# A change to a kernel

A Trainium2 kernel in Tile for eight cores. Each change is traced through the code before it is run; then its result is given, and at the end why.

## The inputs

From the reference program:

~~~python
kernel_name = 'mk_xattn_seq_d1_seqx_r2_4a6faf'
~~~

The reference program's inputs, by name, type and shape, before any split over the cores:

~~~text
x: bfloat16 [2, 2048, 512]
ctx_1024: bfloat16 [2, 77, 512]
L0_xattn_enc_in_w: bfloat16 [1536, 512]
L0_xattn_enc_in_b: bfloat16 [1536]
L0_xattn_enc_out_w: bfloat16 [512, 512]
L0_xattn_enc_out_b: bfloat16 [512]
L0_xattn_enc_ff1_w: bfloat16 [2048, 512]
L0_xattn_enc_ff1_b: bfloat16 [2048]
L0_xattn_enc_ff2_w: bfloat16 [512, 2048]
L0_xattn_enc_ff2_b: bfloat16 [512]
L0_xattn_enc_n1_s: bfloat16 [512]
L0_xattn_enc_n1_b: bfloat16 [512]
L0_xattn_enc_n2_s: bfloat16 [512]
L0_xattn_enc_n2_b: bfloat16 [512]
L0_xattn_enc_rel: bfloat16 [256, 16]
L0_xattn_dec_sa_in_w: bfloat16 [1536, 512]
L0_xattn_dec_sa_in_b: bfloat16 [1536]
L0_xattn_dec_sa_out_w: bfloat16 [512, 512]
L0_xattn_dec_sa_out_b: bfloat16 [512]
L0_xattn_dec_ca_in_w: bfloat16 [1536, 512]
L0_xattn_dec_ca_in_b: bfloat16 [1536]
L0_xattn_dec_ca_out_w: bfloat16 [512, 512]
L0_xattn_dec_ca_out_b: bfloat16 [512]
L0_xattn_dec_ff1_w: bfloat16 [2048, 512]
L0_xattn_dec_ff1_b: bfloat16 [2048]
L0_xattn_dec_ff2_w: bfloat16 [512, 2048]
L0_xattn_dec_ff2_b: bfloat16 [512]
L0_xattn_dec_n1_s: bfloat16 [512]
L0_xattn_dec_n1_b: bfloat16 [512]
L0_xattn_dec_n2_s: bfloat16 [512]
L0_xattn_dec_n2_b: bfloat16 [512]
L0_xattn_dec_n3_s: bfloat16 [512]
L0_xattn_dec_n3_b: bfloat16 [512]
L0_xattn_dec_rel_self: bfloat16 [256, 16]
L0_xattn_dec_rel_cross: bfloat16 [256, 16]
~~~

## The kernel

This version passes the check below. Parts that the changes do not touch are left out, as marked.

~~~python
import concourse.bass as bass
import concourse.tile as tile
from concourse import mybir
from concourse.masks import make_identity
BF = mybir.dt.bfloat16
F32 = mybir.dt.float32
AF = mybir.ActivationFunctionType
ALU = mybir.AluOpType
GROUPS = [list(range(8))]
D, H, T, NCTX = 512, 16, 2048, 77
EPS = 1e-6
SCALE = 32.0 ** -0.5
PRE = "L0_xattn_"
def input_shard_spec():
    all8 = ("core_a", "core_b", "hbm")
    return {
        PRE + "enc_ff1_w": (all8, None),
        PRE + "enc_ff1_b": (all8,),
        PRE + "enc_ff2_w": (all8, None),
        PRE + "enc_ff2_b": (all8,),
        PRE + "enc_rel": (None, all8),
        PRE + "dec_ff1_w": (all8, None),
        PRE + "dec_ff1_b": (all8,),
        PRE + "dec_ff2_w": (None, all8),
        PRE + "dec_sa_out_w": (all8, None),
        PRE + "dec_ca_out_w": (all8, None),
    }
def kernel(tc, ins, outs):
    with (
        tc.sbuf_pool(name="const", bufs=1) as cp,
        tc.sbuf_pool(name="work", bufs=2) as wp,
        tc.psum_pool(name="psum", bufs=1) as pp,
        tc.tile_pool(name="dram", bufs=1, space=bass.MemoryType.DRAM) as dp,
    ):
        with tc.manual_schedule():
            _emit(tc, ins, outs, cp, wp, pp, dp)
def _emit(tc, ins, outs, cp, wp, pp, dp):
    nc = tc.nc
    W = {k[len(PRE):]: v for k, v in ins.items() if k.startswith(PRE)}
    x, ctx, out = ins["x"], ins["ctx_1024"], outs[0]
    mm, act, dve, pool = nc.tensor.matmul, nc.scalar, nc.vector, nc.gpsimd
    psp = nc.sync.partition_id()
    pga = nc.gpsimd.partition_id()
    def ct(name, shape, dt=BF):
        return cp.tile(shape, dt, name=name)
    def wt(name, shape, dt=BF, bufs=None):
        return wp.tile(shape, dt, name=name, tag=name, bufs=bufs)
    epg = tc.sbuf_pool(name="enc", bufs=1)
    ep = epg.__enter__()
    late = {}
    def et(name, shape, dt=BF, bufs=None, tag=None):
        return ep.tile(shape, dt, name=name, tag=tag or name, bufs=bufs)
    def qt(name, shape, dt=BF, bufs=2):
        return late["p"].tile(shape, dt, name=name, tag=name, bufs=bufs)
    def pm(name="m"):
        return pp.tile([128, 512], F32, name=name, tag="m", bufs=2)
    def pmb(name="mb"):
        return pp.tile([128, 1024], BF, name=name, tag="m", bufs=2)
    ident = ct("ident", [128, 128])
    make_identity(nc, ident[:])
    anti = ct("anti", [128, 128])
    pool.memset(anti[:], 0.0)
    pool.affine_select(
        out=anti[:], in_=anti[:], compare_op=ALU.not_equal, fill=1.0, base=-127, pattern=[[1, 128]], channel_multiplier=1
    )
    ones = ct("ones", [128, 32])
    dve.memset(ones[:], 1.0)
    wz = ct("wz", [128, 512])
    dve.memset(wz[:], 0.0)
    def warm(n):
        ps = pm()
        for _ in range(n):
            mm(ps[:], lhsT=wz[:, 0:128], rhs=wz[:], start=True, stop=True)
    mhalf = ct("mhalf", [128, 8], F32)
    dve.memset(mhalf[:], -0.5)
    smr = ct("smr", [128, 9], F32)
    sml = ct("sml", [128, 16], F32)
    dve.memset(smr[:], 0.0)
    dve.memset(sml[:], 0.0)
    vraw = [ct(f"vraw{k}", [128, 128]) for k in range(2)]
    vTf = [ct(f"vTf{k}", [128, 128], F32) for k in range(2)]
    vTb = [ct(f"vTb{k}", [128, 128]) for k in range(2)]
    for k in range(2):
# ... lines 84 to 86 left out
    def vec(eng, name, src, n, k=1):
        c0 = ncol[k]
        ncol[k] += n
        col[name] = (k, c0)
        eng.dma_start(out=vraw[k][c0:c0 + n, 0:src.shape[-1]], in_=src)
    def rows(ap):
        return ap.rearrange("(c p) -> c p", p=128)
    xs = et("xs", [128, 4, D], BF, 1)
    def load_x():
        for b in range(2):
            nc.sync.dma_start(
                out=xs[:, 2 * b:2 * b + 2, :], in_=x[b][bass.ds(psp * 256, 256), :].rearrange("(t p) d -> p t d", p=128)
            )
# ... lines 100 to 109 left out
    vec(nc.scalar, "n1b", rows(W["dec_n1_b"][:]), 4, 0)
    act.preload_act_table_set("natural_log_exp_and_others")
    vec(nc.sync, "sab", W["dec_sa_in_b"][:].rearrange("(t r) -> t r", t=3)[:, bass.ds((psp // 2) * 128, 128)], 3, 0)
    wsn = et("wsn", [128, 3, D])
# ... lines 114 to 125 left out
    def loads_vec():
        vec(nc.gpsimd, "eb", W["enc_in_b"][:].rearrange("(t r) -> t r", t=3)[:, bass.ds(pga * 64, 64)], 3)
        nc.gpsimd.dma_start(out=ebv[:], in_=W["enc_in_b"][bass.ds(pga * 64 + 1024, 64)].partition_broadcast(NCTX))
        for nm, src in (
            ("en1s", "enc_n1_s"), ("en1b", "enc_n1_b"), ("en2s", "enc_n2_s"), ("en2b", "enc_n2_b"),
            ("n2s", "dec_n2_s"), ("n2b", "dec_n2_b"), ("n3s", "dec_n3_s"), ("n3b", "dec_n3_b"),
        ):
            vec(nc.gpsimd, nm, rows(W[src][:]), 4)
        vec(nc.gpsimd, "ef1b", rows(W["enc_ff1_b"][:]), 2)
        vec(nc.gpsimd, "ef2b", W["enc_ff2_b"][:].unsqueeze(0), 1)
        vec(nc.gpsimd, "cab", rows(W["dec_ca_in_b"][:]), 12)
        vec(nc.gpsimd, "f1b", rows(W["dec_ff1_b"][:]), 2)
    def load_enc():
        nc.sync.dma_start(out=cx[:], in_=ctx[:, :, :].rearrange("b k d -> k b d"))
        nc.sync.dma_start(
            out=wen[:], in_=W["enc_in_w"][:, :].rearrange("(t r) d -> r t d", t=3)[bass.ds(psp * 64, 64)]
        )
    def load_xr(j):
        for b in range(2):
            nc.sync.dma_start(out=xr[j][64 * b:64 * b + 64, :], in_=x[b][bass.ds(psp * 64 + 512 * j, 64), :])
    def bcast(name, src, n=128, mk=ct):
        t = mk(name, [n, D])
        nc.gpsimd.dma_start(out=t[:], in_=src.partition_broadcast(n))
        return t
    def tr_load(name, src, mk=ct):
        r, c = src.shape
        t = mk(name, [128, c // 128, r])
        nc.sync.dma_start_transpose(out=t[:], in_=src)
        return t
    def vec_transpose(k):
        ps = pmb()
        nc.tensor.transpose(ps[:, 0:128], vraw[k][:], ident[:])
        dve.tensor_copy(vTf[k][:], ps[:, 0:128])
        dve.tensor_copy(vTb[k][:], ps[:, 0:128])
    def V(name, c=0, n=1):
        k, c0 = col[name]
        return vTf[k][:, c0 + c:c0 + c + n]
    def Vb(name, c=0, n=1):
        k, c0 = col[name]
        return vTb[k][:, c0 + c:c0 + c + n]
    def ln_stats(srcs, name, bufs=None, fast=False):
        n = len(srcs)
        p = srcs[0].shape[0]
        mv = wt(name + "mv", [128, n, 2], F32, bufs)
        for i, s in enumerate(srcs):
            st = wt(name + "st", [128, 6], F32, bufs)
            dve.bn_stats(out=st[0:p, :], in_=s)
            dve.bn_aggr(out=mv[0:p, i, :], in_=st[0:p, :])
        rs = wt(name + "rs", [128, n], F32, bufs)
        ve = wt(name + "ve", [128, n], F32, bufs)
        dve.tensor_scalar(ve[0:p, :], mv[0:p, :, 1], EPS, None, ALU.add)
        if fast:
            act.activation(ve[0:p, :], ve[0:p, :], AF.Ln)
            act.activation(rs[0:p, :], ve[0:p, :], AF.Exp, scale=-0.5)
        else:
            pool.tensor_tensor(rs[0:p, :], ve[0:p, :], mhalf[0:p, 0:n], ALU.pow)
        return mv, rs
    def ln_apply(dst, src, mv, rs, i):
        p = src.shape[0]
        dve.tensor_scalar(dst, src, mv[0:p, i, 0:1], rs[0:p, i:i + 1], ALU.subtract, ALU.mult)
    def ln_apply_act(dst, src, mv, rs, i, name):
        p = src.shape[0]
        nb = wt(name + "nb", [128, 1], F32, 4)
        dve.scalar_tensor_tensor(
            out=nb[0:p, :], in0=mv[0:p, i, 0:1], scalar=-1.0, in1=rs[0:p, i:i + 1], op0=ALU.mult, op1=ALU.mult
        )
        act.activation(dst, src, AF.Identity, bias=nb[0:p, 0:1], scale=rs[0:p, i:i + 1])
    wsr = et("wsr", [128, 4, 384])
    wsf = ct("wsf", [128, 4, 384])
    sbias = ct("sbias", [128, 2], F32)
    svb = ct("svb", [128, 128], F32)
    def self_weights():
        for c in range(4):
            ps = pmb()
            for t in range(3):
                nc.tensor.transpose(ps[:, t * 128:(t + 1) * 128], wsn[:, t, c * 128:(c + 1) * 128], ident[:])
            act.activation(wsr[:, c, :], ps[:, 0:384], AF.Copy)
            dve.tensor_scalar(wsf[:, c, :], wsr[:, c, :], V("n1s", c), None, ALU.mult)
    def self_bias():
        for t in range(2):
            ps = pm()
            for c in range(4):
                mm(ps[:, 0:1], lhsT=wsr[:, c, t * 128:(t + 1) * 128], rhs=Vb("n1b", c), start=c == 0, stop=c == 3)
            dve.tensor_scalar(sbias[:, t:t + 1], ps[:, 0:1], V("sab", t), None, ALU.add)
    def self_vbias():
        n1bb = et("n1bb", [128, 4, 128])
        pool.tensor_copy(n1bb[:], Vb("n1b", 0, 4).unsqueeze(2).to_broadcast([128, 4, 128]))
        ps = pm()
        for c in range(4):
            mm(ps[:, 0:128], lhsT=n1bb[:, c, :], rhs=wsr[:, c, 256:384], start=c == 0, stop=c == 3)
        dve.tensor_tensor(svb[:], ps[:, 0:128], bvb[:], ALU.add)
    qT = ct("qT", [128, T])
    kT = ct("kT", [128, T])
    vS = ct("vS", [128, 16, 128])
    xa = et("xa", [128, 8, 4, 256])
    xall = et("xall", [128, 8, 4, 256])
    def ln_own():
        src = [xs[:, t, :] for t in range(4)]
        xn = et("xn", [128, 4, D], BF, 1)
        st = [ln_stats(src[2 * b:2 * b + 2], "ln1", fast=True) for b in range(2)]
        warm(4)
        vec_transpose(0)
        for t in range(4):
            if t % 2:
                ln_apply_act(xn[:, t, :], src[t], *st[t // 2], t % 2, "ln1")
            else:
                ln_apply(xn[:, t, :], src[t], *st[t // 2], t % 2)
        for b in range(2):
            ps = pmb()
            for c in range(4):
                for t in range(2):
                    nc.tensor.transpose(
                        ps[:, c * 256 + t * 128:c * 256 + (t + 1) * 128], xn[:, 2 * b + t, c * 128:(c + 1) * 128], ident[:]
                    )
            dst = xa[:, b, :, :].rearrange("p c t -> p (c t)")
            if b == 0:
                act.activation(dst, ps[:], AF.Copy)
            else:
                dve.tensor_copy(dst, ps[:])
        xv = xa[:].rearrange("p (u b) c t -> p u b (c t)", b=2)
        for b in range(2):
            dve.tensor_copy(xv[:, 1:4, b, :], xv[:, 0:1, b, :].to_broadcast([128, 3, 1024]))
        exchange(
            xall[:].rearrange("p r c t -> p r (c t)"), xa[:].rearrange("p s c t -> p s (c t)"),
            rearrange="R p S f -> S p R f",
        )
    def qkv(j):
        def xc(c):
            return xall[:, 2 * j:2 * j + 2, c, :]
        for t, dst in ((1, kT), (0, qT)):
            ps = pm()
            for c in range(4):
                mm(ps[:], lhsT=wsf[:, c, t * 128:(t + 1) * 128], rhs=xc(c), start=c == 0, stop=c == 3)
            if t == 0:
                act.activation(dst[:, 512 * j:512 * (j + 1)], ps[:], AF.Identity, bias=sbias[:, t:t + 1])
            else:
                dve.tensor_scalar(dst[:, 512 * j:512 * (j + 1)], ps[:], sbias[:, t:t + 1], None, ALU.add)
            yield
        ps = pm()
        for t in range(4):
            for c in range(4):
                mm(
                    ps[:, t * 128:(t + 1) * 128], lhsT=xall[:, 2 * j + t // 2, c, (t % 2) * 128:(t % 2) * 128 + 128],
                    rhs=wsf[:, c, 256:384], start=c == 0, stop=c == 3,
                )
        dve.tensor_tensor(
            vS[:, 4 * j:4 * j + 4, :], ps[:].rearrange("p (a b) -> p a b", a=4),
            svb[:].unsqueeze(1).to_broadcast([128, 4, 128]), ALU.add,
        )
        yield
    LU, LS = 608, 384
    uD = dp.tile([96, LU], BF, name="uD")
    sD = dp.tile([32, LS], BF, name="sD")
    Tself = ct("Tself", [128, 4, 256])
    Tenc = ct("Tenc", [NCTX, 2, NCTX])
    Tcr = ct("Tcr", [NCTX, H, 64])
    def flip(dst, src):
        p, n = src.shape
        ps = pm()
        mm(ps[0:p, 0:n], lhsT=anti[0:p, 128 - p:128], rhs=src, start=True, stop=True)
        dve.tensor_copy(dst, ps[0:p, 0:n])
    U = et("U", [96, LU])
# ... lines 288 to 291 left out
    fs = et("fs", [128, 4, 256], BF)
    fe = et("fe", [NCTX, 2, NCTX], BF)
    fc = et("fc", [NCTX, H, 64], BF)
    emb = et("emb", [96, 256], F32)
    nf = ct("nf", [96, 1], F32)
    def rel_tables():
        ps = pmb()
        for u in range(2):
            nc.tensor.transpose(ps[0:96, u * 128:(u + 1) * 128], relr[:, u, :], ident[:])
        dve.tensor_copy(emb[:], ps[0:96, 0:256])
        dve.tensor_scalar(nf[:], emb[:, 127:128], -1.0, None, ALU.mult)
        ex = et("ex", [96, 256], BF)
        act.activation(ex[:], emb[:], AF.Exp, bias=nf[:, 0:1])
        dve.tensor_copy(ssb[:, 127:128], ex[32:64, 128:129])
        dve.tensor_copy(ssb[:, 128:255], ex[32:64, 1:128])
        nc.sync.dma_start(out=sD[:], in_=ssb[:])
        e = ex[64:96, 128:205]
        rev = bass.AP(e.tensor, e.offset + 76, [list(e.ap[0]), [-1, 77]])
        dve.tensor_copy(U[64:96, 0:77], rev)
        dve.tensor_copy(U[64:96, 77:204], ex[64:96, 1:128])
        e = emb[0:32, 1:77]
        rev = bass.AP(e.tensor, e.offset + 75, [list(e.ap[0]), [-1, 76]])
        dve.tensor_copy(U[0:32, 0:76], rev)
        dve.tensor_copy(U[0:32, 76:153], emb[0:32, 128:205])
    def load_fs():
        a = sD[:]
        nc.sync.dma_start(out=fs[:], in_=bass.AP(a.tensor, a.offset, [[1, 128], [LS, 4], [1, 256]]))
    def self_flip():
        for hp in range(2):
            flip(Tself[:, 2 * hp:2 * hp + 2, :].rearrange("p a b -> p (a b)"), fs[:, 2 * hp:2 * hp + 2, :].rearrange("p a b -> p (a b)"))
    def other_dmas():
        nc.sync.dma_start(out=uD[:], in_=U[:])
        a = uD[:]
        nc.sync.dma_start(out=fe[:], in_=bass.AP(a.tensor, a.offset, [[1, NCTX], [LU, 2], [1, NCTX]]))
        nc.sync.dma_start(out=fc[:], in_=bass.AP(a.tensor, a.offset + 64 * LU + psp * 64, [[1, NCTX], [LU, H], [1, 64]]))
    def other_flips():
        flip(Tenc[:].rearrange("p a b -> p (a b)"), fe[:].rearrange("p a b -> p (a b)"))
        for hp in range(2):
            flip(Tcr[:, 8 * hp:8 * hp + 8, :].rearrange("p a b -> p (a b)"), fc[:, 8 * hp:8 * hp + 8, :].rearrange("p a b -> p (a b)"))
        rg = et("rg", [96, 256], F32, tag="fs")
        rh = et("rh", [96, 256], F32)
        dve.tensor_scalar(rg[:], emb[:], nf[:, 0:1], -35.0, ALU.add, ALU.max)
        dve.tensor_scalar(rh[:], emb[:], nf[:, 0:1], 35.0, ALU.add, ALU.min)
        dve.tensor_tensor(rg[:], rg[:], rh[:], ALU.not_equal)
        dve.tensor_reduce(smr[0:96, 8:9], rg[:], axis=mybir.AxisListType.X, op=ALU.max)
        dve.tensor_scalar(smr[0:96, 8:9], smr[0:96, 8:9], 1e30, None, ALU.mult)
    a2a = [ct(f"a2a{j}", [128, 8, 64]) for j in range(4)]
    def att_scores(j, i):
        qs = 128 * max(i - 4 * j, 0)
        P2 = []
        for pr in range(2):
            S = pp.tile([128, 2, 512], F32, name="S", tag="S", bufs=2)
            for hh in range(2):
                h = 2 * pr + hh
                mm(
                    S[:, hh, qs:512], lhsT=kT[32 * h:32 * h + 32, i * 128:(i + 1) * 128],
                    rhs=qT[32 * h:32 * h + 32, 512 * j + qs:512 * (j + 1)], start=True, stop=True,
                    tile_position=(32 * h, 0),
                )
            P = wt("P", [128, 2, 512], BF, 6)
            act.activation(P[:, :, qs:512], S[:, :, qs:512], AF.Exp, scale=SCALE)
            P2.append(P)
        return P2
    def att_mask(j, i, P2):
        r = i - 4 * j
        if r < -1:
            return
        qs = 128 * max(r, 0)
        t0, n = (128, 128) if r < 0 else (0, min(256, 512 - qs))
        for pr in range(2):
            dve.tensor_tensor(
                P2[pr][:, :, qs:qs + n], P2[pr][:, :, qs:qs + n], Tself[:, 2 * pr:2 * pr + 2, t0:t0 + n], ALU.mult
            )
    acc = {}
    pend = []
    def att_values(j, i, P2):
        qs = 128 * max(i - 4 * j, 0)
        last = 4 * j + 3
        if i == 0:
            acc["O"] = pp.tile([128, 512], F32, name="O", tag="O")
            acc["D"] = pp.tile([128, 512], F32, name="Dn", tag="Dn")
        O, Dn = acc["O"], acc["D"]
        for h in range(4):
            mm(
                O[32 * h:32 * h + 32, qs:512], lhsT=vS[:, i, 32 * h:32 * h + 32], rhs=P2[h // 2][:, h % 2, qs:512],
                start=i == 0, stop=i == last, tile_position=(0, 32 * h),
            )
        for h in range(4):
            mm(
                Dn[32 * h:32 * h + 32, qs:512], lhsT=ones[:], rhs=P2[h // 2][:, h % 2, qs:512],
                start=i == 0, stop=i == last, tile_position=(0, 32 * h),
            )
        if i == last:
            rr = recip(Dn[:], 128, 512, j)
            def finish():
                on = wt("on", [128, 8, 64])
                dve.tensor_tensor(on[:].rearrange("p a b -> p (a b)"), O[:], rr[:], ALU.mult)
                exchange(a2a[j][:], on[:], rearrange="R p S f -> S p R f")
            pend.append(finish)
    def recip(d, p, n, c):
        ld = wt("ld", [128, 512], F32, 1)
        act.activation(ld[0:p, 0:n], d, AF.Ln, accum_out=sml[0:p, c:c + 1])
        rr = wt("rr", [128, 512], F32)
        act.activation(rr[0:p, 0:n], ld[0:p, 0:n], AF.Exp, scale=-1.0, accum_out=smr[0:p, c:c + 1])
        return rr
    def exchange(dst, src, **kw):
        with tc.collective(replica_groups=GROUPS, shared_outs=[dst], sems=1) as cc:
            (recv,) = cc.sems
            inc = cc.remote_dma_broadcast_einops(dst, src, remote_sem=recv, **kw)
            cc.wait_inc(recv, inc, acquire=[dst])
    NB = 2 * NCTX
    kcT = ct("kcT", [128, 4, 2, NCTX])
    vc = ct("vc", [NCTX, 2, D])
    def affine_T(src_bf, sname, bname, dst):
        for cc in range(2):
# ... lines 407 to 412 left out
            for c2 in range(2):
                c = 2 * cc + c2
                sv = ps[:, c2 * 512:c2 * 512 + 156].rearrange("p (b k) -> p b k", b=2)[:, :, 0:NCTX]
                dv = dst[:, c, :].rearrange("p (b k) -> p b k", b=2)
                if sname is None:
                    dve.tensor_copy(dv, sv)
                elif c2 == 0:
                    act.activation(dv, sv, AF.Identity, bias=V(bname, c), scale=V(sname, c))
                else:
                    dve.tensor_scalar(dv, sv, V(sname, c), V(bname, c), ALU.mult, ALU.add)
    def encoder():
        mv, rs = ln_stats([cx[:, b, :] for b in range(2)], "eln")
# ... lines 425 to 469 left out
        ps = pm()
# ... lines 471 to 491 left out
        ps = pmb()
# ... lines 493 to 497 left out
        O = pm()
# ... lines 499 to 547 left out
        ps = pm()
# ... lines 549 to 563 left out
        for oc in range(4):
# ... lines 565 to 573 left out
        for b in range(2):
            ps = pm()
            for c in range(4):
                mm(
                    ps[0:NCTX, :], lhsT=mT[:, c, b * NCTX:(b + 1) * NCTX], rhs=wckv[:, c, 512:1024], start=c == 0, stop=c == 3
                )
            dve.tensor_tensor(vc[:, b, :], ps[0:NCTX, :], bcv[:], ALU.add)
        yield
    qcb = ct("qcb", [128, 4], F32)
# ... lines 583 to 585 left out
    def w1v(m, c):
        return late["wg"][:, m // 2, c * 256 + (m % 2) * 128:c * 256 + (m % 2) * 128 + 128]
    def w2v(m):
        return late["wg"][:, m // 2, 1024 + (m % 2) * 512:1536 + (m % 2) * 512]
    def f1bv(m):
        return f1b[:, m:m + 1]
    f1b = ct("f1b", [128, 16], F32)
    def projv(k, c):
        return pg[:, :, k * 256 + c * 64:k * 256 + c * 64 + 64]
    def tr_to(dst, src):
        nc.sync.dma_start_transpose(out=dst, in_=src)
    def fold_weights():
        ps = pm()
        for oc in range(4):
            for c in range(4):
                mm(ps[:, oc:oc + 1], lhsT=wcq[:, c, oc * 128:(oc + 1) * 128], rhs=Vb("n2b", c), start=c == 0, stop=c == 3)
        dve.tensor_tensor(qcb[:], ps[:, 0:4], V("cab", 0, 4), ALU.add)
        for c in range(4):
            dve.tensor_scalar(wcq[:, c, :], wcq[:, c, :], V("n2s", c), None, ALU.mult)
    def fold_ff():
        ps = pm()
        w1m = wm[:, 0:1024].rearrange("p (c r) -> p c r", c=4)
        for oc in range(2):
            for c in range(4):
                mm(ps[:, oc:oc + 1], lhsT=w1m[:, c, oc * 128:(oc + 1) * 128], rhs=Vb("n3b", c), start=c == 0, stop=c == 3)
        fb = wt("fb", [128, 2], F32, 1)
        dve.tensor_tensor(fb[:], ps[:, 0:2], V("f1b", 0, 2), ALU.add)
        dve.tensor_copy(wm[:, 2048:2050], fb[:])
        dve.tensor_tensor(wm[:, 2050:2052], fb[:], wm[:, 2048:2050], ALU.subtract)
        for c in range(4):
            dve.tensor_scalar(w1m[:, c, :], w1m[:, c, :], V("n3s", c), None, ALU.mult)
    def post(j):
        fast = j >= 2
        def pm(tag=None):
            if j < 3:
                return pp.tile([128, 512], F32, name="m", tag="m", bufs=2)
            if tag:
                return pp.tile([128, 512], F32, name=tag, tag=tag)
            return pp.tile([128, 2, 512], F32, name="S", tag="S", bufs=2)[:, 0, :]
        def ln_T(y, name, c, mid):
            mv, rs = ln_stats([y], name, fast=fast)
            pool.tensor_copy(sml[:, c:c + 1], mv[:, 0, 1:2])
            mid()
            yield
            yn = wt(name + "n", [128, D])
            ln_apply(yn[:], y, mv, rs, 0)
            yield
            ps = pmb() if j < 3 else pm().bitcast(BF)
            for c in range(4):
                nc.tensor.transpose(ps[:, c * 128:(c + 1) * 128], yn[:, c * 128:(c + 1) * 128], ident[:])
            yT = wt(name + "T", [128, 4, 128])
            dve.tensor_copy(yT[:].rearrange("p a b -> p (a b)"), ps[:, 0:512])
            yield
            return yT
        xb = qt("xb", [128, D], F32)
        pool.tensor_tensor(xb[:], xr[j][:], bso[:], ALU.add)
        yield
        ps = pm()
        av = a2a[j][:].rearrange("p (g b) q -> p g (b q)", b=2)
        for g in range(4):
            mm(ps[:], lhsT=av[:, g, :], rhs=projv(0, g), start=g == 0, stop=g == 3)
        y1 = qt("y1", [128, D], F32)
        dve.tensor_tensor(y1[:], ps[:], xb[:], ALU.add)
        y1b = qt("y1b", [128, D], F32)
        yT = yield from ln_T(y1[:], "ln2", 8 + j, lambda: pool.tensor_tensor(y1b[:], y1[:], bco[:], ALU.add))
        ps = pm()
        for oc in range(4):
            for c in range(4):
                mm(
                    ps[:, oc * 128:(oc + 1) * 128], lhsT=wcq[:, c, oc * 128:(oc + 1) * 128], rhs=yT[:, c, :],
                    start=c == 0, stop=c == 3,
                )
        qc = qt("qc", [128, 4, 128])
        dve.tensor_tensor(
            qc[:], ps[:].rearrange("p (a b) -> p a b", a=4), qcb[:].unsqueeze(2).to_broadcast([128, 4, 128]), ALU.add
        )
        yield
        Pc = qt("Pc", [NCTX, 4, 4, 2, 64])
        for rp in range(2):
            pss = [pm(), pm()]
            for oc in range(4):
                for b in range(2):
                    o0 = oc * 128 + b * 64
                    for r2 in range(2):
                        rg = 2 * rp + r2
                        sl = slice(32 * rg, 32 * rg + 32)
                        mm(
                            pss[r2][0:NCTX, o0:o0 + 64], lhsT=kcT[sl, oc, b, :], rhs=qc[sl, oc, b * 64:(b + 1) * 64],
                            start=True, stop=True, tile_position=(32 * rg, 0),
                        )
            for r2 in range(2):
                rg = 2 * rp + r2
                act.activation(Pc[:, rg].rearrange("p a b c -> p (a b c)"), pss[r2][0:NCTX, :], AF.Exp, scale=SCALE)
            yield
        if j == 0:
            for rg in range(4):
                tv = Tcr[:].rearrange("p (o r) q -> p o r q", r=4)[:, :, rg, :]
                for b in range(2):
                    dve.tensor_tensor(Pc[:, rg, :, b, :], Pc[:, rg, :, b, :], tv, ALU.mult)
            yield
        O, Dn = pm("O"), pm("Dn")
        for rg in range(4):
            mm(
                Dn[32 * rg:32 * rg + 32, :], lhsT=ones[0:NCTX, :], rhs=Pc[:, rg].rearrange("p a b c -> p (a b c)"),
                start=True, stop=True, tile_position=(0, 32 * rg),
            )
        rr = recip(Dn[:], 128, 512, 4 + j)
        for oc in range(4):
            for b in range(2):
                for rg in range(4):
                    h = oc * 4 + rg
                    o0 = oc * 128 + b * 64
                    mm(
                        O[32 * rg:32 * rg + 32, o0:o0 + 64], lhsT=vc[:, b, 32 * h:32 * h + 32], rhs=Pc[:, rg, oc, b, :],
                        start=True, stop=True, tile_position=(0, 32 * rg),
                    )
        yield
        oT = qt("oT", [128, 4, 128])
        dve.tensor_tensor(oT[:].rearrange("p a b -> p (a b)"), O[:], rr[:], ALU.mult)
        yield
        ps = pm()
        for c in range(4):
            mm(ps[:], lhsT=oT[:, c, :], rhs=projv(1, c), start=c == 0, stop=c == 3)
        y2 = qt("y2", [128, D], F32)
        dve.tensor_tensor(y2[:], ps[:], y1b[:], ALU.add)
        y2b = qt("y2b", [128, D], F32)
        yT = yield from ln_T(y2[:], "ln3", 12 + j, lambda: pool.tensor_tensor(y2b[:], y2[:], bf2[:], ALU.add))
        if "f1b" not in late:
            late["f1b"] = True
            dve.tensor_tensor(
                f1b[:].rearrange("p (r m) -> p r m", r=8), late["wg"][:, :, 2048:2050], late["wg"][:, :, 2050:2052], ALU.add
            )
        hT = qt("hT", [128, 16, 128])
        for m4 in range(4):
            ps = pm()
            for m1 in range(4):
                m = 4 * m4 + m1
                for c in range(4):
                    mm(
                        ps[:, m1 * 128:(m1 + 1) * 128], lhsT=w1v(m, c), rhs=yT[:, c, :],
                        start=c == 0, stop=c == 3,
                    )
            for m1 in range(4):
                m = 4 * m4 + m1
                pv = ps[:, m1 * 128:(m1 + 1) * 128]
                if fast and m4 % 2 == 0:
                    act.activation(hT[:, m, :], pv, AF.Relu, bias=f1bv(m))
                else:
                    dve.tensor_scalar(hT[:, m, :], pv, f1bv(m), 0.0, ALU.add, ALU.max)
            yield
        ps = pm()
        for m in range(16):
            mm(ps[:], lhsT=hT[:, m, :], rhs=w2v(m), start=m == 0, stop=m == 15)
        yo = qt("yo", [128, D], BF)
        dve.tensor_tensor(yo[:], ps[:], y2b[:], ALU.add)
        og = qt("og", [128, 8, D], BF)
        exchange(og[:], yo[:], repeat="R p f -> S p R f")
        yield
        for b in range(2):
            nc.sync.dma_start(
                out=out[b][512 * j:512 * (j + 1), :].rearrange("(r i) d -> i r d", i=64), in_=og[64 * b:64 * b + 64, :, :]
            )
    def adv(g, n=1):
        for _ in range(n):
            next(g, None)
    def rest(g):
        for _ in g:
            pass
    def both(*gs):
        gs = list(gs)
        done = object()
        while gs:
            gs = [g for g in gs if next(g, done) is not done]
            yield
    blocks = [(j, i) for j in range(4) for i in range(4 * j + 4)]
    state = {}
    ready = [0]
    def scores_upto(n):
        while len(state_order) <= n and len(state_order) < 4 * ready[0] * (ready[0] + 1) // 2:
            m = len(state_order)
            state[m] = att_scores(*blocks[m])
            state_order.append(m)
            masked.append(False)
    def mask_upto(n):
        for m in range(min(n + 1, len(state_order))):
            if not masked[m]:
                att_mask(*blocks[m], state[m])
                masked[m] = True
    state_order, masked = [], []
    def att_step(n, fill):
        scores_upto(n)
        mask_upto(n)
        scores_upto(n + 2)
        mask_upto(n + 1)
        for f in pend[:]:
            f()
            pend.remove(f)
        fill()
        att_values(*blocks[n], state.pop(n))
    load_enc()
    loads_vec()
    warm(6)
    rel_tables()
    load_fs()
    tr_to(pmn[:, 0:256].rearrange("p (c r) -> p c r", c=4), W["dec_sa_out_w"][:, :])
    tr_to(pmn[:, 256:512].rearrange("p (c r) -> p c r", c=4), W["dec_ca_out_w"][:, :])
    weo = tr_load("weo", W["enc_out_w"][:, :], et)
    we1 = tr_load("we1", W["enc_ff1_w"][:, :], et)
    we2 = tr_load("we2", W["enc_ff2_w"][:, :], et)
    tr_to(wm[:, 0:1024].rearrange("p (c r) -> p c r", c=4), W["dec_ff1_w"][:, :])
    tr_to(wm[:, 1024:2048].rearrange("p (c r) -> p c r", c=2), W["dec_ff2_w"][:, :])
    wckv = tr_load("wckv", W["dec_ca_in_w"][512:1536, :])
    wcq = tr_load("wcq", W["dec_ca_in_w"][0:512, :])
    beo = bcast("beo", W["enc_out_b"][:], NCTX, et)
    bso = bcast("bso", W["dec_sa_out_b"][:])
    bcv = bcast("bcv", W["dec_ca_in_b"][1024:1536], NCTX)
    bco = bcast("bco", W["dec_ca_out_b"][:])
    bf2 = bcast("bf2", W["dec_ff2_b"][:])
    other_dmas()
    warm(8)
    ln_own()
    for j in range(4):
        load_xr(j)
    self_weights()
    self_bias()
    self_vbias()
    vec_transpose(1)
    self_flip()
    en = encoder()
    adv(en, 2)
    other_flips()
    adv(en, 2)
    q0, q1, q2, q3 = (qkv(j) for j in range(4))
    rest(q0)
    ready[0] = 1
    for n in range(0, 4):
        att_step(n, lambda: (adv(q1, 1), adv(en, 1)))
    rest(q1)
    ready[0] = 2
    for n in range(4, 12):
        att_step(n, lambda: (adv(q2, 1), adv(en, 1)))
        if n == 6:
            fold_ff()
            exchange(pg[:], pmn[:], repeat="R p f -> S p R f")
        if n == 9:
            rest(q2)
            ready[0] = 3
    for n in range(12, 18):
        att_step(n, lambda: (adv(en, 1), adv(q3, 1)))
    rest(en)
    rest(q3)
    ready[0] = 4
    epg.__exit__(None, None, None)
    with tc.sbuf_pool(name="late", bufs=1) as late["p"]:
        late["wg"] = qt("wg", [128, 8, 2052], BF, 1)
        exchange(late["wg"][:], wm[:], repeat="R p f -> S p R f")
        fold_weights()
        p0, p1, p2, p3 = post(0), post(1), post(2), post(3)
        fill = both(p0, p1)
        for n in range(18, 28):
            att_step(n, lambda: adv(fill, 1))
        fill = both(p0, p1, p2)
        for n in range(28, 40):
            att_step(n, lambda: adv(fill, 1))
        for f in pend:
            f()
        rest(both(p0, p1, p2, p3))
~~~

## The check

Each version is built for the chip and then run in the instruction-level simulator with its race detector on. The run must end, and the outputs must be finite and agree with the reference within bounds. A version can fail by a data race, a semaphore race, a deadlock, NaN or inf, wrong values, a read of memory that it has not written, or a refusal by the build. The simulator fills memory that was never written with NaN and refuses most reads of bytes that still belong to an earlier tile. Tile gives a tile its slot at its first write; tiles of one tag take their slots in the order in which the code first writes them, while other ready work may be reordered; a deadlock over slots is found when the kernel is built.

## Change 1, to the kernel above

~~~diff
--- before.py
+++ after.py
@@ -53,9 +53,9 @@
     def qt(name, shape, dt=BF, bufs=2):
         return late["p"].tile(shape, dt, name=name, tag=name, bufs=bufs)
     def pm(name="m"):
-        return pp.tile([128, 512], F32, name=name, tag="m", bufs=2)
+        return pp.tile([128, 512], F32, name=name, tag="m", bufs=3)
     def pmb(name="mb"):
-        return pp.tile([128, 1024], BF, name=name, tag="m", bufs=2)
+        return pp.tile([128, 1024], BF, name=name, tag="m", bufs=3)
     ident = ct("ident", [128, 128])
     make_identity(nc, ident[:])
     anti = ct("anti", [128, 128])
@@ -73,8 +73,8 @@
             mm(ps[:], lhsT=wz[:, 0:128], rhs=wz[:], start=True, stop=True)
     mhalf = ct("mhalf", [128, 8], F32)
     dve.memset(mhalf[:], -0.5)
-    smr = ct("smr", [128, 9], F32)
-    sml = ct("sml", [128, 16], F32)
+    smr = ct("smr", [128, 13], F32)
+    sml = ct("sml", [128, 20], F32)
     dve.memset(smr[:], 0.0)
     dve.memset(sml[:], 0.0)
     vraw = [ct(f"vraw{k}", [128, 128]) for k in range(2)]
@@ -200,6 +200,8 @@
             for t in range(3):
                 nc.tensor.transpose(ps[:, t * 128:(t + 1) * 128], wsn[:, t, c * 128:(c + 1) * 128], ident[:])
             act.activation(wsr[:, c, :], ps[:, 0:384], AF.Copy)
+    def self_fold():
+        for c in range(4):
             dve.tensor_scalar(wsf[:, c, :], wsr[:, c, :], V("n1s", c), None, ALU.mult)
     def self_bias():
         for t in range(2):
@@ -207,8 +209,8 @@
             for c in range(4):
                 mm(ps[:, 0:1], lhsT=wsr[:, c, t * 128:(t + 1) * 128], rhs=Vb("n1b", c), start=c == 0, stop=c == 3)
             dve.tensor_scalar(sbias[:, t:t + 1], ps[:, 0:1], V("sab", t), None, ALU.add)
+    n1bb = et("n1bb", [128, 4, 128])
     def self_vbias():
-        n1bb = et("n1bb", [128, 4, 128])
         pool.tensor_copy(n1bb[:], Vb("n1b", 0, 4).unsqueeze(2).to_broadcast([128, 4, 128]))
         ps = pm()
         for c in range(4):
@@ -223,13 +225,15 @@
         src = [xs[:, t, :] for t in range(4)]
         xn = et("xn", [128, 4, D], BF, 1)
         st = [ln_stats(src[2 * b:2 * b + 2], "ln1", fast=True) for b in range(2)]
-        warm(4)
+        warm(2)
         vec_transpose(0)
+        self_weights()
         for t in range(4):
             if t % 2:
                 ln_apply_act(xn[:, t, :], src[t], *st[t // 2], t % 2, "ln1")
             else:
                 ln_apply(xn[:, t, :], src[t], *st[t // 2], t % 2)
+        xv = xa[:].rearrange("p (u b) c t -> p u b (c t)", b=2)
         for b in range(2):
             ps = pmb()
             for c in range(4):
@@ -240,11 +244,13 @@
             dst = xa[:, b, :, :].rearrange("p c t -> p (c t)")
             if b == 0:
                 act.activation(dst, ps[:], AF.Copy)
+                self_fold()
             else:
                 dve.tensor_copy(dst, ps[:])
-        xv = xa[:].rearrange("p (u b) c t -> p u b (c t)", b=2)
         for b in range(2):
             dve.tensor_copy(xv[:, 1:4, b, :], xv[:, 0:1, b, :].to_broadcast([128, 3, 1024]))
+        self_bias()
+        self_vbias()
         exchange(
             xall[:].rearrange("p r c t -> p r (c t)"), xa[:].rearrange("p s c t -> p s (c t)"),
             rearrange="R p S f -> S p R f",
@@ -324,8 +330,9 @@
         a = uD[:]
         nc.sync.dma_start(out=fe[:], in_=bass.AP(a.tensor, a.offset, [[1, NCTX], [LU, 2], [1, NCTX]]))
         nc.sync.dma_start(out=fc[:], in_=bass.AP(a.tensor, a.offset + 64 * LU + psp * 64, [[1, NCTX], [LU, H], [1, 64]]))
+    def enc_flip():
+        flip(Tenc[:].rearrange("p a b -> p (a b)"), fe[:].rearrange("p a b -> p (a b)"))
     def other_flips():
-        flip(Tenc[:].rearrange("p a b -> p (a b)"), fe[:].rearrange("p a b -> p (a b)"))
         for hp in range(2):
             flip(Tcr[:, 8 * hp:8 * hp + 8, :].rearrange("p a b -> p (a b)"), fc[:, 8 * hp:8 * hp + 8, :].rearrange("p a b -> p (a b)"))
         rg = et("rg", [96, 256], F32, tag="fs")
@@ -333,60 +340,59 @@
         dve.tensor_scalar(rg[:], emb[:], nf[:, 0:1], -35.0, ALU.add, ALU.max)
         dve.tensor_scalar(rh[:], emb[:], nf[:, 0:1], 35.0, ALU.add, ALU.min)
         dve.tensor_tensor(rg[:], rg[:], rh[:], ALU.not_equal)
-        dve.tensor_reduce(smr[0:96, 8:9], rg[:], axis=mybir.AxisListType.X, op=ALU.max)
-        dve.tensor_scalar(smr[0:96, 8:9], smr[0:96, 8:9], 1e30, None, ALU.mult)
+        dve.tensor_reduce(smr[0:96, 12:13], rg[:], axis=mybir.AxisListType.X, op=ALU.max)
+        dve.tensor_scalar(smr[0:96, 12:13], smr[0:96, 12:13], 1e30, None, ALU.mult)
     a2a = [ct(f"a2a{j}", [128, 8, 64]) for j in range(4)]
-    def att_scores(j, i):
-        qs = 128 * max(i - 4 * j, 0)
-        P2 = []
-        for pr in range(2):
-            S = pp.tile([128, 2, 512], F32, name="S", tag="S", bufs=2)
-            for hh in range(2):
-                h = 2 * pr + hh
-                mm(
-                    S[:, hh, qs:512], lhsT=kT[32 * h:32 * h + 32, i * 128:(i + 1) * 128],
-                    rhs=qT[32 * h:32 * h + 32, 512 * j + qs:512 * (j + 1)], start=True, stop=True,
-                    tile_position=(32 * h, 0),
-                )
-            P = wt("P", [128, 2, 512], BF, 6)
-            act.activation(P[:, :, qs:512], S[:, :, qs:512], AF.Exp, scale=SCALE)
-            P2.append(P)
-        return P2
-    def att_mask(j, i, P2):
-        r = i - 4 * j
+    QW = 256
+    def att_scores(J, i):
+        qs = 128 * max(i - 2 * J, 0)
+        S = pp.tile([128, 4, QW], F32, name="S", tag="S", bufs=2)
+        for h in (0, 2, 1, 3):
+            mm(
+                S[:, h, qs:QW], lhsT=kT[32 * h:32 * h + 32, i * 128:(i + 1) * 128],
+                rhs=qT[32 * h:32 * h + 32, QW * J + qs:QW * (J + 1)], start=True, stop=True,
+                tile_position=(32 * h, 0),
+            )
+        P = wt("P", [128, 4, QW], BF, 6)
+        act.activation(P[:, :, qs:QW], S[:, :, qs:QW], AF.Exp, scale=SCALE)
+        return P
+    def att_mask(J, i, P):
+        r = i - 2 * J
         if r < -1:
             return
         qs = 128 * max(r, 0)
-        t0, n = (128, 128) if r < 0 else (0, min(256, 512 - qs))
-        for pr in range(2):
-            dve.tensor_tensor(
-                P2[pr][:, :, qs:qs + n], P2[pr][:, :, qs:qs + n], Tself[:, 2 * pr:2 * pr + 2, t0:t0 + n], ALU.mult
-            )
+        t0, n = (128, 128) if r < 0 else (0, QW - qs)
+        dve.tensor_tensor(P[:, :, qs:qs + n], P[:, :, qs:qs + n], Tself[:, :, t0:t0 + n], ALU.mult)
     acc = {}
     pend = []
-    def att_values(j, i, P2):
-        qs = 128 * max(i - 4 * j, 0)
-        last = 4 * j + 3
+    def att_values(J, i, P):
+        qs = 128 * max(i - 2 * J, 0)
+        last = 2 * J + 1
         if i == 0:
-            acc["O"] = pp.tile([128, 512], F32, name="O", tag="O")
-            acc["D"] = pp.tile([128, 512], F32, name="Dn", tag="Dn")
-        O, Dn = acc["O"], acc["D"]
+            acc["OD"] = pp.tile([128, 2, QW], F32, name="OD", tag="OD")
+        OD = acc["OD"]
         for h in range(4):
             mm(
-                O[32 * h:32 * h + 32, qs:512], lhsT=vS[:, i, 32 * h:32 * h + 32], rhs=P2[h // 2][:, h % 2, qs:512],
+                OD[32 * h:32 * h + 32, 0, qs:QW], lhsT=vS[:, i, 32 * h:32 * h + 32], rhs=P[:, h, qs:QW],
                 start=i == 0, stop=i == last, tile_position=(0, 32 * h),
             )
         for h in range(4):
             mm(
-                Dn[32 * h:32 * h + 32, qs:512], lhsT=ones[:], rhs=P2[h // 2][:, h % 2, qs:512],
+                OD[32 * h:32 * h + 32, 1, qs:QW], lhsT=ones[:], rhs=P[:, h, qs:QW],
                 start=i == 0, stop=i == last, tile_position=(0, 32 * h),
             )
         if i == last:
-            rr = recip(Dn[:], 128, 512, j)
+            rr = recip(OD[:, 1, :], 128, QW, J)
+            if J % 2 == 0:
+                acc["on"] = wt("on", [128, 8, 64])
+            on = acc["on"]
             def finish():
-                on = wt("on", [128, 8, 64])
-                dve.tensor_tensor(on[:].rearrange("p a b -> p (a b)"), O[:], rr[:], ALU.mult)
-                exchange(a2a[j][:], on[:], rearrange="R p S f -> S p R f")
+                h0 = 4 * (J % 2)
+                dve.tensor_tensor(
+                    on[:, h0:h0 + 4, :].rearrange("p a b -> p (a b)"), OD[:, 0, :], rr[:, 0:QW], ALU.mult
+                )
+                if J % 2:
+                    exchange(a2a[J // 2][:], on[:], rearrange="R p S f -> S p R f")
             pend.append(finish)
     def recip(d, p, n, c):
         ld = wt("ld", [128, 512], F32, 1)
@@ -618,10 +624,10 @@
         fast = j >= 2
         def pm(tag=None):
             if j < 3:
-                return pp.tile([128, 512], F32, name="m", tag="m", bufs=2)
-            if tag:
-                return pp.tile([128, 512], F32, name=tag, tag=tag)
-            return pp.tile([128, 2, 512], F32, name="S", tag="S", bufs=2)[:, 0, :]
+                return pp.tile([128, 512], F32, name="m", tag="m", bufs=3)
+            if tag == "Dn":
+                return pp.tile([128, 2, QW], F32, name="OD", tag="OD")[:].rearrange("p a b -> p (a b)")
+            return pp.tile([128, 4, QW], F32, name="S", tag="S", bufs=2)[:, 0:2, :].rearrange("p a b -> p (a b)")
         def ln_T(y, name, c, mid):
             mv, rs = ln_stats([y], name, fast=fast)
             pool.tensor_copy(sml[:, c:c + 1], mv[:, 0, 1:2])
@@ -647,7 +653,7 @@
         y1 = qt("y1", [128, D], F32)
         dve.tensor_tensor(y1[:], ps[:], xb[:], ALU.add)
         y1b = qt("y1b", [128, D], F32)
-        yT = yield from ln_T(y1[:], "ln2", 8 + j, lambda: pool.tensor_tensor(y1b[:], y1[:], bco[:], ALU.add))
+        yT = yield from ln_T(y1[:], "ln2", 12 + j, lambda: pool.tensor_tensor(y1b[:], y1[:], bco[:], ALU.add))
         ps = pm()
         for oc in range(4):
             for c in range(4):
@@ -661,35 +667,35 @@
         )
         yield
         Pc = qt("Pc", [NCTX, 4, 4, 2, 64])
-        for rp in range(2):
-            pss = [pm(), pm()]
+        for rg in range(4):
+            ps = pm()
+            sl = slice(32 * rg, 32 * rg + 32)
             for oc in range(4):
                 for b in range(2):
                     o0 = oc * 128 + b * 64
-                    for r2 in range(2):
-                        rg = 2 * rp + r2
-                        sl = slice(32 * rg, 32 * rg + 32)
-                        mm(
-                            pss[r2][0:NCTX, o0:o0 + 64], lhsT=kcT[sl, oc, b, :], rhs=qc[sl, oc, b * 64:(b + 1) * 64],
-                            start=True, stop=True, tile_position=(32 * rg, 0),
-                        )
-            for r2 in range(2):
-                rg = 2 * rp + r2
-                act.activation(Pc[:, rg].rearrange("p a b c -> p (a b c)"), pss[r2][0:NCTX, :], AF.Exp, scale=SCALE)
-            yield
+                    mm(
+                        ps[0:NCTX, o0:o0 + 64], lhsT=kcT[sl, oc, b, :], rhs=qc[sl, oc, b * 64:(b + 1) * 64],
+                        start=True, stop=True, tile_position=(32 * rg, 0),
+                    )
+            act.activation(Pc[:, rg].rearrange("p a b c -> p (a b c)"), ps[0:NCTX, :], AF.Exp, scale=SCALE)
+            if rg % 2 or not fast:
+                yield
         if j == 0:
             for rg in range(4):
                 tv = Tcr[:].rearrange("p (o r) q -> p o r q", r=4)[:, :, rg, :]
                 for b in range(2):
                     dve.tensor_tensor(Pc[:, rg, :, b, :], Pc[:, rg, :, b, :], tv, ALU.mult)
             yield
-        O, Dn = pm("O"), pm("Dn")
+        Dn = pm("Dn")
         for rg in range(4):
             mm(
                 Dn[32 * rg:32 * rg + 32, :], lhsT=ones[0:NCTX, :], rhs=Pc[:, rg].rearrange("p a b c -> p (a b c)"),
                 start=True, stop=True, tile_position=(0, 32 * rg),
             )
-        rr = recip(Dn[:], 128, 512, 4 + j)
+        rr = recip(Dn[:], 128, 512, 8 + j)
+        if not fast:
+            yield
+        O = pm()
         for oc in range(4):
             for b in range(2):
                 for rg in range(4):
@@ -709,7 +715,7 @@
         y2 = qt("y2", [128, D], F32)
         dve.tensor_tensor(y2[:], ps[:], y1b[:], ALU.add)
         y2b = qt("y2b", [128, D], F32)
-        yT = yield from ln_T(y2[:], "ln3", 12 + j, lambda: pool.tensor_tensor(y2b[:], y2[:], bf2[:], ALU.add))
+        yT = yield from ln_T(y2[:], "ln3", 16 + j, lambda: pool.tensor_tensor(y2b[:], y2[:], bf2[:], ALU.add))
         if "f1b" not in late:
             late["f1b"] = True
             dve.tensor_tensor(
@@ -757,11 +763,11 @@
         while gs:
             gs = [g for g in gs if next(g, done) is not done]
             yield
-    blocks = [(j, i) for j in range(4) for i in range(4 * j + 4)]
+    blocks = [(J, i) for J in range(8) for i in range(2 * J + 2)]
     state = {}
     ready = [0]
     def scores_upto(n):
-        while len(state_order) <= n and len(state_order) < 4 * ready[0] * (ready[0] + 1) // 2:
+        while len(state_order) <= n and len(state_order) < 2 * ready[0] * (2 * ready[0] + 1):
             m = len(state_order)
             state[m] = att_scores(*blocks[m])
             state_order.append(m)
@@ -786,54 +792,59 @@
     loads_vec()
     warm(6)
     rel_tables()
+    other_dmas()
     load_fs()
     tr_to(pmn[:, 0:256].rearrange("p (c r) -> p c r", c=4), W["dec_sa_out_w"][:, :])
     tr_to(pmn[:, 256:512].rearrange("p (c r) -> p c r", c=4), W["dec_ca_out_w"][:, :])
     weo = tr_load("weo", W["enc_out_w"][:, :], et)
     we1 = tr_load("we1", W["enc_ff1_w"][:, :], et)
     we2 = tr_load("we2", W["enc_ff2_w"][:, :], et)
+    warm(8)
+    ln_own()
     tr_to(wm[:, 0:1024].rearrange("p (c r) -> p c r", c=4), W["dec_ff1_w"][:, :])
     tr_to(wm[:, 1024:2048].rearrange("p (c r) -> p c r", c=2), W["dec_ff2_w"][:, :])
     wckv = tr_load("wckv", W["dec_ca_in_w"][512:1536, :])
     wcq = tr_load("wcq", W["dec_ca_in_w"][0:512, :])
+    for j in range(4):
+        load_xr(j)
     beo = bcast("beo", W["enc_out_b"][:], NCTX, et)
     bso = bcast("bso", W["dec_sa_out_b"][:])
     bcv = bcast("bcv", W["dec_ca_in_b"][1024:1536], NCTX)
     bco = bcast("bco", W["dec_ca_out_b"][:])
     bf2 = bcast("bf2", W["dec_ff2_b"][:])
-    other_dmas()
-    warm(8)
-    ln_own()
-    for j in range(4):
-        load_xr(j)
-    self_weights()
-    self_bias()
-    self_vbias()
     vec_transpose(1)
+    en = encoder()
+    adv(en, 1)
+    enc_flip()
     self_flip()
-    en = encoder()
-    adv(en, 2)
-    other_flips()
-    adv(en, 2)
+    adv(en, 3)
     q0, q1, q2, q3 = (qkv(j) for j in range(4))
+    adv(q0, 1)
+    adv(en, 1)
+    adv(q0, 1)
+    adv(en, 1)
     rest(q0)
+    adv(en, 1)
     ready[0] = 1
-    for n in range(0, 4):
-        att_step(n, lambda: (adv(q1, 1), adv(en, 1)))
-    rest(q1)
+    adv(q1, 1)
+    att_step(0, lambda: (adv(en, 1),))
+    att_step(1, lambda: (adv(q1, 1),))
+    att_step(2, lambda: (adv(en, 1),))
+    att_step(3, lambda: rest(q1))
     ready[0] = 2
-    for n in range(4, 12):
-        att_step(n, lambda: (adv(q2, 1), adv(en, 1)))
+    for n in range(4, 18):
+        att_step(n, lambda: adv(en, 1) if n % 4 else adv(q2, 1))
         if n == 6:
+            other_flips()
+        if n == 8:
             fold_ff()
             exchange(pg[:], pmn[:], repeat="R p f -> S p R f")
-        if n == 9:
-            rest(q2)
-            ready[0] = 3
-    for n in range(12, 18):
-        att_step(n, lambda: (adv(en, 1), adv(q3, 1)))
+    rest(q2)
+    ready[0] = 3
+    for n in range(18, 28):
+        att_step(n, lambda: adv(en, 1) if n % 3 else adv(q3, 1))
+    rest(q3)
     rest(en)
-    rest(q3)
     ready[0] = 4
     epg.__exit__(None, None, None)
     with tc.sbuf_pool(name="late", bufs=1) as late["p"]:
@@ -841,12 +852,13 @@
         exchange(late["wg"][:], wm[:], repeat="R p f -> S p R f")
         fold_weights()
         p0, p1, p2, p3 = post(0), post(1), post(2), post(3)
-        fill = both(p0, p1)
-        for n in range(18, 28):
-            att_step(n, lambda: adv(fill, 1))
-        fill = both(p0, p1, p2)
-        for n in range(28, 40):
-            att_step(n, lambda: adv(fill, 1))
+        fill = both(p0)
+        for n in range(28, 34):
+            att_step(n, lambda: adv(p0, 1))
+        for n in range(34, 50):
+            att_step(n, lambda: adv(p0 if n % 2 else p1, 1))
+        for n in range(50, 72):
+            att_step(n, lambda: (adv(p1 if n % 2 else p2, 1), adv(p0, 1)))
         for f in pend:
             f()
         rest(both(p0, p1, p2, p3))
~~~

### Trace

1. The diff, hunk by hunk.
- `pm`/`pmb`: tag "m" goes from 2 to 3 slots.
- `smr` becomes 13 columns and `sml` 20.
- `self_weights` is split into transposes and `self_fold`. `n1bb` moves out of its function.
- `ln_own` now calls `self_weights`, `self_fold`, `self_bias` and `self_vbias` before its exchange.
- `enc_flip` is split from `other_flips`. The relative-table flag moves to `smr` column 12.
- Attention uses 256-query blocks: `S` [128,4,256], one `P`, and a single tile `OD` [128,2,256] that replaces `O` and `Dn`.
- `finish` fills `on` in halves and exchanges only on odd J.
- `post`: new tile choices for j=3, new columns, one `ps` per `rg`, extra yields, `O` from "m" or "S".
- `blocks`, `scores_upto`, the load order and the fill schedule change.

2. PSUM space. "m" takes 3 x 2 KiB = 3 banks. `S` is 4 x 256 x 4 = 4096 B, so 2 slots take 4 banks. `OD` is 2 x 256 x 4 = 2048 B, one bank. The sum is 8 of 8, as before (2 + 4 + 1 + 1). It fits on the printed tags.

3. Statistics columns. Attention `recip(..., J)` uses 0 to 7, post `8 + j` uses 8 to 11, and the flag uses 12, giving 13 in `smr`. In `sml`, `12 + j` and `16 + j` end at 19, giving 20. No overlap.

4. Do the moved weight calls read something too early? `vec_transpose(0)` writes `vTf[0]` and `vTb[0]` before `self_weights()`. `self_fold` reads `V("n1s", c)`, and its `wsr` was written by the activation in `self_weights`. `self_bias` reads `sab` and `n1b`; the printed loads put both in k=0. The loads of `wsn` and `bvb` are left out. `Vb("n3b")` in `fold_ff` at n=8 follows `vec_transpose(1)`. `other_dmas` follows `rel_tables`, which writes `U`. `self_flip` precedes `other_flips`, whose `rg` takes the "fs" slot.

5. Block counts. J has 2J+2 blocks, so the first 2r values of J have 2r(2r+1): 6, 20, 42, 72. The last steps are n = 1, 5, 11, 19, 29, 41, 55, 71. At ready=1, steps 0 to 3 look ahead to block 5, which is allowed. Steps 4 to 17 reach 19, and steps 18 to 27 reach 29, below 42. The keys of J=1 end at 512, which `q0` covers. `rest(q1)`, `rest(q2)` and `rest(q3)` each precede the matching `ready`.

6. Mask geometry. For J=1, i=1, r=-1: columns 0:128 are multiplied by table 128:256. For r=0, n=256 uses table 0:256. For r=1, qs=128 and n=128 use table 0:128. This matches the older 256-wide band. For J=0, i=0, qs=0.

7. Can the "rr" slots (2) lock? p0 reaches its reciprocal at n=43 and `oT` at n=47. p1 does so at 53 and 57, p2 at 64 and 66. Attention makes an `rr` at 41, 55 and 71, and `finish` uses it before any further fill. At 55 only p1's and attention's are live, which is two. No third tile is outstanding.

8. Can "m" lock through `O = pm()` held over a yield? p0 holds one from 45 to 47, p1 from 55 to 57, p2 from 64 to 66. Other steps take tiles that they read before yielding. One slot held leaves two. `OD` has one slot: J+1 first writes it in `att_values`, after `pend` has issued the read of `OD[:, 0, :]`. That closes as well.

9. `a2a`: J even writes `on[:, 0:4, :]`, J odd `on[:, 4:8, :]`, then the exchange into `a2a[J // 2]`. 256 columns are 4 shards of 64. `a2a[2]` is exchanged at n=42, and p2 first reads it at 52. The order holds.

10. The `S` banks. `S[:, h, :]` takes 1024 B per head, so h=0 and h=1 share one bank and h=2 and h=3 the other. The matmuls use `tile_position=(32 * h, 0)`, four different row tiles, each writing all 128 partitions. Formerly `S[:, hh, ...]` gave each head a full 2 KiB bank. The new order `(0, 2, 1, 3)` puts another matmul between two writers of a bank, but no wait. The Trainium skill's PSUM page states that different row tiles may not access one bank at once and that software must order them. This is a real chip hazard. The columns are disjoint and the queue is one engine's, so whether the race detector reports it is not settled by the printed text.

11. The `OD` bank. Does `start` of the second half disturb the first half? The whole tile is one 2 KiB bank. At i=0 the first loop writes `OD[32h:32h+32, 0, 0:256]` with `start=i == 0`, that is True, setting the bits of columns 0 to 255 in quadrant h. The second loop writes `OD[32h:32h+32, 1, 0:256]`, also with start True. By the same skill page, such a matmul clears the bits of the whole bank in the quadrants it writes and leaves the data. After i=0, columns 0:256 hold the value sum of block 0 with bits clear, while columns 256:512 hold the denominator with bits set.

12. First trip, J=0: at i=1, qs=128 and start is False. The value matmul meets clear bits in columns 128:256 and overwrites. The denominator adds both blocks. Queries 128 to 255 lose key block 0 in the numerator only. Middle trip, J=3: i=1 overwrites all 256 columns, then i=2 to 7 add. Last, J=7: block 0 is lost among 16. Nothing in between reissues block 0 or seeds the bank, and earlier `O` and `Dn` had separate banks, so this is new.

13. Size of the effect: the first 128 keys vanish from the numerator for every query past 127 while their weights remain in the denominator. The outputs stay finite, since the denominator is whole. The error passes through `on`, `a2a` and `y1` into `out`.

14. Remaining post code. For j=3, `[:, 0:2, :].rearrange(...)` is 512 contiguous fp32, one bank, and `.bitcast(BF)` gives 1024 columns. The `rg` loop writes one row tile per `ps`. `O` and `Dn` there use start and stop True per piece and accumulate nothing, so cleared bits do no harm.

15. Weighing. The lost block 0 in `OD` follows on every schedule. The row-tile sharing in `S` is met earlier if the detector models it, which stays only possible. Space, slots and ordering otherwise close. The forecast is finite, wrong outputs, with a bank conflict report as the alternative.

Verdict before the run: it gives wrong values (chance of passing: 4 in 100).

### Result

The version failed with a data race.

~~~text
concourse.bass_interp.WorkerRaceCondition: Worker process crashed during simulation: 1 (exit code 1), 2 (exit code 1), 3 (exit code 1), 4 (exit code 1), 5 (exit code 1), 6 (exit code 1), 7 (exit code 1), 8 (exit code 1)
Worker 1 raised bass_rust.PsumBankConflict: PSUM bank conflict (core 0): PE WRITE(S_541) and the earlier PE WRITE(S_541) both use PSUM bank 3, partitions 0-31, and nothing orders them: the earlier instruction is PE instruction #272 and engine PE is only synchronized with PE instructions through #222. PSUM collision: two Tensor Engine matmuls from different row tiles (stationary operands at SBUF partitions 0 and 32, tiling mode 32x128) write the same PSUM bank quadrant (partitions 0-127 and 0-127) without ordering. The PE array runs different row tiles of one tiling mode concurrently; on trn2 t [cut]
Prior Instruction I-542 :  PE Matmult out=[dt.float32@S_541_set:[[1024, 128], [1, 256]]] in=[dt.bfloat16@qT_170_set:[[2048, 32], [1, 256]], dt.bfloat16@kT_171_set:[[2048, 32], [1, 128]]] start_tensor_calc=True stop_tensor_calc=True tile_size=(32, 128) tile_position=(0, 0) ldweights=False  layer=timed_kernel
Current Instruction I-544 :  PE Matmult out=[dt.float32@S_541_set+256:[[1024, 128], [1, 256]]] in=[dt.bfloat16@qT_170_set+65536:[[2048, 32], [1, 256]], dt.bfloat16@kT_171_set+65536:[[2048, 32], [1, 128]]] start_tensor_calc=True stop_tensor_calc=True tile_size=(32, 128) tile_position=(32, 0) ldweights=False  layer=timed_kernel
Prior Instruction Traceback:
File "kernel.py", line 36, in kernel
_emit(tc, ins, outs, cp, wp, pp, dp)
File "kernel.py", line 830, in _emit
att_step(0, lambda: (adv(en, 1),))
File "kernel.py", line 782, in att_step
scores_upto(n)
File "kernel.py", line 772, in scores_upto
~~~

## Trying a fix

Step 10: PE instruction #272, I-542 (`tile_position=(0, 0)`), and I-544 (`(32, 0)`, offset 256) are heads 0 and 1 in bank 3 of `S_541`, unordered. Each head needs its own bank. Step 11's `OD` clearing also needs mending: the denominator must not start a second time.

~~~diff
--- before.py
+++ after.py
@@ -347,13 +347,15 @@
     def att_scores(J, i):
         qs = 128 * max(i - 2 * J, 0)
-        S = pp.tile([128, 4, QW], F32, name="S", tag="S", bufs=2)
-        for h in (0, 2, 1, 3):
-            mm(
-                S[:, h, qs:QW], lhsT=kT[32 * h:32 * h + 32, i * 128:(i + 1) * 128],
-                rhs=qT[32 * h:32 * h + 32, QW * J + qs:QW * (J + 1)], start=True, stop=True,
-                tile_position=(32 * h, 0),
-            )
         P = wt("P", [128, 4, QW], BF, 6)
-        act.activation(P[:, :, qs:QW], S[:, :, qs:QW], AF.Exp, scale=SCALE)
+        for pr in range(2):
+            S = pp.tile([128, 2, 512], F32, name="S", tag="S", bufs=2)
+            for hh in range(2):
+                h = 2 * pr + hh
+                mm(
+                    S[:, hh, qs:QW], lhsT=kT[32 * h:32 * h + 32, i * 128:(i + 1) * 128],
+                    rhs=qT[32 * h:32 * h + 32, QW * J + qs:QW * (J + 1)], start=True, stop=True,
+                    tile_position=(32 * h, 0),
+                )
+            act.activation(P[:, 2 * pr:2 * pr + 2, qs:QW], S[:, :, qs:QW], AF.Exp, scale=SCALE)
         return P
     def att_mask(J, i, P):
@@ -380,5 +382,5 @@
             mm(
                 OD[32 * h:32 * h + 32, 1, qs:QW], lhsT=ones[:], rhs=P[:, h, qs:QW],
-                start=i == 0, stop=i == last, tile_position=(0, 32 * h),
+                start=False, stop=i == last, tile_position=(0, 32 * h),
             )
         if i == last:
~~~

Each head now fills half of its own bank, and a slot is rewritten only after its `activation`. Two `S` slots of 4096 B keep PSUM at 8 banks. In `OD`, the value matmul at i=0 clears each quadrant's bits, so the denominator overwrites its clear columns once and then adds. The risks are a build rule against `start=False` on a group's first matmul, and slot or race faults in the reordered schedule that the early crash hid. Chance of passing: 77 in 100.

The patched version stopped with an error in the simulator.

~~~text
concourse.bass_interp.WorkerFailure: Worker process crashed during simulation: 1 (exit code 1), 2 (exit code 1), 3 (exit code 1), 4 (exit code 1), 5 (exit code 1), 6 (exit code 1), 7 (exit code 1), 8 (exit code 1)
Worker 1 raised RuntimeError: I-610: start=False matmul into OD_582 outside an open accumulation group in that PSUM bank (none started, already stopped, or the data belongs to another group): missing start=True?
(The other workers' errors are in this exception's `raised`, and on stderr.)
~~~

### A second try, on top of the first

The bank conflict in `S` is not reported again, but the first patch fell short in `OD`. The message refuses I-610, a `start=False` matmul into `OD_582`. It prints no columns; between `OD_582` and I-610 lie more than the eight matmuls of J=0, i=0, and by the count I-610 is the first denominator matmul at J=0, i=1. There the value matmul of the same quadrant, with `stop=i == last`, had already stopped the group, and the denominator's `start=False` matmul came after it. Restoring its `start=i == 0` would again clear the value half's bits, as step 11 found. The repair here opens both halves with one start. A zero product of `wz` over all 512 columns and 128 partitions does that; both loops then only add. A value matmul must not stop the group before the denominator's last one, so only the denominator stops it. The `post` tiles start every piece and accumulate nothing over pieces.

~~~diff
--- before.py
+++ after.py
@@ -373,9 +373,10 @@
         if i == 0:
             acc["OD"] = pp.tile([128, 2, QW], F32, name="OD", tag="OD")
+            mm(acc["OD"][:].rearrange("p a b -> p (a b)"), lhsT=wz[:, 0:128], rhs=wz[:], start=True, stop=False)
         OD = acc["OD"]
         for h in range(4):
             mm(
                 OD[32 * h:32 * h + 32, 0, qs:QW], lhsT=vS[:, i, 32 * h:32 * h + 32], rhs=P[:, h, qs:QW],
-                start=i == 0, stop=i == last, tile_position=(0, 32 * h),
+                start=False, stop=False, tile_position=(0, 32 * h),
             )
         for h in range(4):
~~~

The zero product starts one group over the whole bank and sets every bit, so each later `start=False` matmul finds its columns open and adds to zero or to its own sum. Each quadrant is stopped only by its last denominator matmul, after the value matmuls. Space is unchanged: `wz` exists and `OD` stays one bank. The risk is that the check does not join a full-width start with 32-column tiles, or that a later schedule fault now shows. Chance of passing: 77 in 100.

The patched version passed the check.

The run confirms both repairs together; no run tested the value loop's `stop=False` alone, and the patched version was not run on a chip. It cures both faults. It adds a zero matmul for each of the 8 values of J and gives up the four-head `S` tile with one `activation` per block. Each `S` bank now holds 256 of 512 columns. `QW`, the third "m" slot and the one-bank `OD` stay.

## Why change 1 failed

The deciding rule is on the PSUM skill page: different row tiles may not access one bank at the same time, and software must order them. Disjoint columns do not help, and issue order is no wait. Before the change each head's half of `S` filled a whole bank. A chip would be harmed too: the page reports error 1004 for such pairs at 4 or more fp32 columns, and here there are 256. This kernel was not run on one.

The second fault rests on the zero-region rule of the same page, which step 11 gives; the separate `O` and `Dn` banks kept it away before. By that page, a group's first matmul without a start is right where an earlier start in the bank left its columns clear, so the first try's `OD` would add correctly on a chip. The simulator's group check is stricter: it wants a `start=False` matmul inside an open accumulation group, and the value loop's stop had closed it before I-610. One start over both halves, with no stop before the denominator's last matmul, satisfies both.

The trace in hindsight. Step 10 had the banks, the row tiles and the missing wait right. It went wrong at "whether the race detector reports it is not settled". The check runs with the race detector on, and the result shows that it reports this pair, at disjoint columns. The page states the rule for the bank, with no exception for disjoint columns.

Step 15 then called its detection "only possible" and forecast wrong values instead. Nothing orders the two writes on any schedule, and `scores_upto(n)` issues them before the first `att_values`, so the conflict came first.

The second fault, steps 11 to 13, agrees with the skill page, but no run showed its wrong values: the first run stopped earlier, and the first try's version no longer had the second start and was refused for lacking an open group. The patched version does not have the fault, since one start opens all 512 columns of `OD`. The slot, block and column counts in steps 2, 3, 5, 7 and 8 recount correctly.

To carry over. When a change narrows a PSUM tile so that several heads share a 2 KiB bank, list the row tile of every matmul that writes the bank. Matmuls from two different row tiles of one tiling mode that write the same 32-partition quadrant of the bank without a wait or an explicit drain between them are a bank conflict, whatever their columns, and another matmul of that mode between them orders nothing. When two accumulations are open at once in the same quadrants of a bank, no start may come there after the first. To satisfy the simulator's group check as well, one start can cover both, with the stop only after the last matmul of either.
